# A change to a kernel

A Trainium2 kernel in Tile for eight cores. Each change is traced through the code before it is run; then its result is given, and at the end why.

## The inputs

From the reference program:

~~~python
kernel_name = 'mk_xattn_seq_d2_seqx_r8_9d7c83'
~~~

The reference program's inputs, by name, type and shape, before any split over the cores:

~~~text
x: bfloat16 [32, 64, 128]
ctx_768: bfloat16 [32, 64, 96]
L0_xattn_Wq1: bfloat16 [128, 1024]
L0_xattn_Wk1: bfloat16 [128, 1024]
L0_xattn_Wv1: bfloat16 [128, 1024]
L0_xattn_Wo1: bfloat16 [1024, 128]
L0_xattn_bo1: bfloat16 [128]
L0_xattn_Wq2: bfloat16 [128, 1024]
L0_xattn_Wk2: bfloat16 [96, 1024]
L0_xattn_Wv2: bfloat16 [96, 1024]
L0_xattn_Wo2: bfloat16 [1024, 128]
L0_xattn_bo2: bfloat16 [128]
L0_xattn_Wp: bfloat16 [128, 1024]
L0_xattn_bp: bfloat16 [1024]
L0_xattn_Wf: bfloat16 [512, 128]
L0_xattn_bf: bfloat16 [128]
L0_xattn_g1: bfloat16 [128]
L0_xattn_b1: bfloat16 [128]
L0_xattn_g2: bfloat16 [128]
L0_xattn_b2: bfloat16 [128]
L0_xattn_g3: bfloat16 [128]
L0_xattn_b3: bfloat16 [128]
L1_xattn_Wq: bfloat16 [128, 128]
L1_xattn_bq: bfloat16 [128]
L1_xattn_Wk: bfloat16 [96, 128]
L1_xattn_bk: bfloat16 [128]
L1_xattn_Wv: bfloat16 [96, 128]
L1_xattn_bv: bfloat16 [128]
L1_xattn_Wo: bfloat16 [128, 128]
L1_xattn_bo: bfloat16 [128]
L1_xattn_ln_g: bfloat16 [128]
L1_xattn_ln_b: bfloat16 [128]
L1_xattn_W1: bfloat16 [128, 512]
L1_xattn_b1: bfloat16 [512]
L1_xattn_W2: bfloat16 [512, 128]
L1_xattn_b2: bfloat16 [128]
~~~

## The kernel

This version passes the check below. Lines that stand in the diff are not repeated here, as marked.

~~~python
import concourse.bass as bass
from concourse import mybir
BF = mybir.dt.bfloat16
F32 = mybir.dt.float32
ALU = mybir.AluOpType
ACT = mybir.ActivationFunctionType
AX = mybir.AxisListType
PSUM = bass.MemoryType.PSUM
CORES = ("core_a", "core_b", "hbm")
# ... lines 10 to 15 stand in the diff
    I = ins
    x_in = I["x"][:, :, :].rearrange("b s d -> (b s) d").rearrange("(t p) d -> p t d", p=128)
    c_in = I["ctx_768"][:, :, :].rearrange("b s d -> (b s) d").rearrange("(t p) d -> p t d", p=128)
    PE, AC, DV = mybir.EngineType.PE, mybir.EngineType.Activation, mybir.EngineType.DVE
    with (
# ... lines 21 to 28 stand in the diff
        def load(shape, src, nm, eng=nc.sync):
            t = wp.tile(shape, BF, name=nm)
            eng.dma_start(out=t[:], in_=src)
            return t
        def w2(key, r, c, nm):
            return load([r, c], I[key][:, :], nm)
        def wch(key, n, nm):
            return load([128, n, 128], I[key][:, :].rearrange("(c p) d -> p c d", p=128), nm)
        def row(t, r, off, key):
            n = I[key].shape[0]
            nc.sync.dma_start(out=t[r : r + 1, off : off + n], in_=I[key][:].unsqueeze(0))
        ident = wp.tile([128, 128], BF, name="ident")
        p1r = wp.tile([2, 128], BF, name="p1r")
        p2r = wp.tile([7, 128], BF, name="p2r")
        br = wp.tile([128, 2176], BF, name="br")
        BO = {}
        off = 0
        for key, n in (("L0_xattn_bo1", 128), ("L0_xattn_bo2", 128), ("L0_xattn_bp", 1024), ("L0_xattn_bf", 128), ("L1_xattn_bo", 128), ("L1_xattn_b1", 512), ("L1_xattn_b2", 128)):
            BO[key] = off
            off += n
# ... lines 49 to 78 stand in the diff
        brow("L0_xattn_bf")
        Wq = w2("L1_xattn_Wq", 128, 128, "Wq")
        Wo = w2("L1_xattn_Wo", 128, 128, "Wo")
        brow("L1_xattn_bo")
        W1 = w2("L1_xattn_W1", 128, 512, "W1")
        brow("L1_xattn_b1")
        W2 = wch("L1_xattn_W2", 4, "W2")
        brow("L1_xattn_b2")
        epst = wp.tile([128, 1], F32, name="epst")
        nc.vector.memset(epst[:], EPS)
        ind = wp.tile([128, 2], BF, name="ind")
        nc.vector.memset(ind[:], 0.0)
        nc.vector.memset(ind[0:64, 0:1], 1.0)
        nc.vector.memset(ind[64:128, 1:2], 1.0)
        e0 = wp.tile([128, 128], BF, name="e0")
        nc.vector.memset(e0[:], 0.0)
        nc.vector.memset(e0[0:1, :], 1.0)
        ctxT = ap.tile([97, 256], BF, name="ctxT")
        nc.vector.memset(ctxT[96:97, :], 1.0)
        kmask = wp.tile([128, 16], F32, name="kmask")
        nc.gpsimd.memset(kmask[:], 1.0)
        nc.gpsimd.affine_select(out=kmask[:], in_=kmask[:], compare_op=ALU.is_ge, fill=0.0, base=0, pattern=[[-8, 16]], channel_multiplier=1)
        nc.gpsimd.affine_select(out=kmask[:], in_=kmask[:], compare_op=ALU.is_ge, fill=0.0, base=7, pattern=[[8, 16]], channel_multiplier=-1)
        v1 = ap.tile([128, 4, 8, 2, 9], BF, name="v1")
        nc.gpsimd.memset(v1[:], 0.0)
        nc.gpsimd.memset(v1[0:64, :, :, 0, 8:9], 1.0)
        nc.gpsimd.memset(v1[64:128, :, :, 1, 8:9], 1.0)
        def big(nm):
            return pb.tile([128, 512], F32, name=nm, tag="b")
        def small(nm, shape, dt=F32):
            return psm.tile(shape, dt, name=nm, tag="s")
        mm = nc.tensor.matmul
        def scopy(o, i):
            nc.scalar.copy(o, i)
        def vcopy(o, i):
# ... lines 114 to 245 stand in the diff
                f = lo + 128 * c
                mm(ps[:, 128 * c : 128 * c + 128], br[:, bo + f : bo + f + 128], e0[:], start=(c == 0), stop=False, skip_group_check=True)
            for c in range(4):
# ... lines 249 to 457 stand in the diff
        for p in range(2):
            nc.sync.dma_start(out=o4[p], in_=every[p][:].rearrange("p r t f -> p r (t f)"))
~~~

## The check

Each version is built for the chip and then run in the instruction-level simulator with its race detector on. The run must end, and the outputs must be finite and agree with the reference within bounds. A version can fail by a data race, a semaphore race, a deadlock, NaN or inf, wrong values, a read of memory that it has not written, or a refusal by the build. The simulator fills memory that was never written with NaN and refuses most reads of bytes that still belong to an earlier tile. Tile gives a tile its slot at its first write; tiles of one tag take their slots in the order in which the code first writes them, while other ready work may be reordered; a deadlock over slots is found when the kernel is built.

## Change 1, to the kernel above

~~~diff
--- before.py
+++ after.py
@@ -10,6 +10,31 @@
 EPS = 1e-5
 def input_shard_spec():
     return {"x": (CORES, None, None), "ctx_768": (CORES, None, None)}
+ORDER = """
+ln0a:D ctx:P ectx:A prm1:P ln0b:A eprm1:D 0.2.K1:P 0.2.K0:P 0.2.eK1:D 1.2.K0:P 0.2.eK0:A 1.2.K1:P 0.0.L3:D
+1.2.eK0:A 1.0.L3:D 0.0.TR:P 1.2.eK1:D 1.0.TR:P 1.0.H:D 0.0.H:D 1.1.Q0:P 1.1.K1:P 1.1.eQ0:A 1.1.Q1:P 1.1.eK1:D
+0.1.Q1:P 1.1.eQ1:A 0.1.K1:P 0.1.eQ1:D 0.1.Q0:P 0.1.eK1:A 1.1.T1:P 0.1.eQ0:D 1.1.S1:P 0.1.T1:P 1.1.M1:D 0.1.S1:P
+1.1.K0:P 0.1.M1:D 0.1.K0:P 1.1.eK0:A 0.1.V0:P 0.1.eK0:D 1.1.V0:P 0.1.eV0:A 1.1.T0:P 1.1.eV0:D 0.1.S0:P 1.1.S0:P
+0.1.M0:D 1.1.B1:P 1.1.V1:P 1.1.X1:A 1.1.M0:D 0.1.V1:P 0.1.B1:P 1.1.eV1:A 0.1.eV1:D 1.1.B0:P 0.1.X1:A 0.1.T0:P
+1.1.O1:P 1.1.X0:A 0.1.B0:P 1.1.eO1:D 0.1.O1:P 0.1.X0:A 1.1.O0:P 0.1.eO1:D 1.1.U0:P 1.1.eO0:A k1:P 1.1.U1:P
+1.1.C0:D 0.1.O0:P ek1:D 1.1.R0:P 1.1.C1:D 0.1.eO0:A 0.1.U0:P 1.1.N0:D 1.1.Wb:P 0.1.U1:P 1.1.R1:P 0.1.C0:D
+0.2.V0:P 0.1.C1:D 0.1.R0:P 1.1.N1:D 0.2.eV0:A 1.1.W0:P 0.1.N0:D 0.1.Wb:P 1.1.W1:P 0.1.R1:P 1.1.xb:A 1.1.L1:D
+0.1.W0:P 0.1.N1:D 1.1.L2:A 0.2.V1:P 1.2.V0:P 1.1.L3:D 0.2.eV1:A 0.1.W1:P 1.2.eV0:D prm2:P 1.2.V1:P 0.1.xb:A
+eprm2:D 0.1.L1:D 1.1.TR:P 1.2.eV1:A 1.1.H:D 0.1.L2:A 1.2.Q0:P 0.1.L3:D 1.2.Q1:P 1.2.eQ0:A v1:P 1.2.eQ1:D
+0.1.TR:P 1.2.S0:P ev1:D 1.2.T1:P 1.2.S1:P 0.1.H:D 1.2.T0:P 1.2.M0:D 0.2.Q0:P 0.2.Q1:P 1.2.M1:D 0.2.eQ0:A
+1.2.B0:P 0.2.eQ1:D 1.2.B1:P 1.2.X0:A 0.2.S0:P 1.2.X1:A 0.2.T0:P 0.2.M0:D 0.2.S1:P 1.2.O0:P 0.2.M1:D 0.2.T1:P
+1.2.eO0:A 0.2.B0:P 1.2.O1:P 0.2.X0:A 0.2.B1:P 1.2.eO1:D 1.2.U0:P 0.2.X1:A 1.2.U1:P 0.2.U0:P 0.2.O0:P 1.2.C0:D
+0.2.C0:D 1.2.C1:D 1.2.R0:P 0.2.eO0:A 1.2.R1:P 1.2.N0:D 0.2.R0:P 1.2.Wb:P 1.2.N1:D 0.2.U1:P 0.2.O1:P 1.2.W0:P
+0.2.C1:D 0.2.eO1:A 0.2.N0:D 0.2.R1:P 0.2.Wb:P 0.2.N1:D 1.2.W1:P 0.2.W0:P 1.2.xb:A 1.2.L1:D 0.2.W1:P 1.2.L2:A
+0.2.L1:D 0.2.xb:A 1.2.L3:D 0.2.L2:A 1.2.TR:P PG1:A 0.2.L3:D 1.2.H:D 0.2.TR:P 1.3.GA:P 0.2.H:D 0.3.GA:P 1.3.G1:A
+1.3.G0:A 0.3.AA:P 0.3.G0:A 1.3.Xb:P 0.3.G1:A 1.3.AA:P 0.3.Y0:D PE1:A 0.3.Y1:D 0.3.Xb:P 0.3.X0_:P 1.3.Y0:D
+0.3.X1_:P 1.3.Y1:D 1.3.X0_:P 0.3.eX:D 1.3.X1_:P 0.3.QP:P 1.3.eX:A 0.3.eQ:D 1.3.QP:P 0.3.S0:P 1.3.eQ:D 0.3.T:P
+0.3.M0:D 1.3.S0:P 1.3.S1:P 1.3.M0:D 0.3.B0:P 1.3.T:P 0.3.X0:A 1.3.M1:D 0.3.S1:P 1.3.B0:P 0.3.M1:D 0.3.O0:P
+1.3.B1:P 1.3.X0:A 0.3.B1:P 1.3.X1:A 1.3.O0:P 0.3.X1:A 1.3.O1:P 1.3.rc:D 0.3.O1:P 1.3.on:D 0.3.rc:D 1.3.TO:P
+0.3.on:D 1.3.eT:A 0.3.TO:P 1.3.OP:P 0.3.eT:A 1.3.L1:D 0.3.OP:P 0.3.L1:D 1.3.L2:A 0.3.L2:A 1.3.L3:D PG2:A
+0.3.L3:D 1.3.TR:P 1.3.H:D 0.3.TR:P 1.3.HP:P 0.3.H:D 0.3.HP:P 1.3.J0:A 1.3.J1:A 0.3.PR:P 0.3.J1:A 0.3.J0:A
+1.3.PR:P 0.3.Y20:P 1.3.Y20:P 0.3.Y21:P 1.3.Y21:P 0.3.ey:A 1.3.ey:D
+"""
 def kernel(tc, ins, outs):
     nc = tc.nc
     out = outs[0][:, :, :].rearrange("b s d -> (b s) d")
@@ -21,8 +46,8 @@
         tc.tile_pool(name="w", bufs=1) as wp,
         tc.tile_pool(name="a", bufs=1) as ap,
         tc.tile_pool(name="t", bufs=2) as tp,
-        tc.tile_pool(name="ps", bufs=5, space=PSUM) as pb,
-        tc.tile_pool(name="pss", bufs=3, space=PSUM) as psm,
+        tc.tile_pool(name="ps", bufs=6, space=PSUM) as pb,
+        tc.tile_pool(name="pss", bufs=2, space=PSUM) as psm,
         tc.manual_schedule(engines={PE, AC, DV}),
     ):
         nc.scalar.preload_act_table_set("natural_log_exp_and_others")
@@ -49,30 +74,31 @@
         def brow(key):
             row(br, 0, BO[key], key)
         xs0 = load([128, 2, 128], x_in, "x0")
+        for t, r, keys in ((p1r, 0, ("g1", "b1")),):
+            for i, key in enumerate(keys):
+                nc.gpsimd.dma_start(out=t[i : i + 1, :], in_=I["L0_xattn_" + key][:].unsqueeze(0))
         nc.gpsimd.memset(ident[:], 0.0)
         nc.gpsimd.affine_select(out=ident[:], in_=ident[:], compare_op=ALU.not_equal, fill=1.0, base=0, pattern=[[-1, 128]], channel_multiplier=1)
-        nc.gpsimd.dma_start(out=p1r[0:1, :], in_=I["L0_xattn_g1"][:].unsqueeze(0))
-        nc.gpsimd.dma_start(out=p1r[1:2, :], in_=I["L0_xattn_b1"][:].unsqueeze(0))
-        nc.gpsimd.memset(br[:], 0.0)
         ctx = load([128, 2, 96], c_in, "ctx")
         Wk2 = w2("L0_xattn_Wk2", 96, 1024, "Wk2")
         Wq1 = w2("L0_xattn_Wq1", 128, 1024, "Wq1")
         Wk1 = w2("L0_xattn_Wk1", 128, 1024, "Wk1")
+        Wv1 = w2("L0_xattn_Wv1", 128, 1024, "Wv1")
         Wk = wp.tile([97, 128], BF, name="Wk")
         nc.sync.dma_start(out=Wk[0:96, :], in_=I["L1_xattn_Wk"][:, :])
         row(Wk, 96, 0, "L1_xattn_bk")
-        Wv1 = w2("L0_xattn_Wv1", 128, 1024, "Wv1")
         Wv2 = w2("L0_xattn_Wv2", 96, 1024, "Wv2")
-        brow("L0_xattn_bo1")
-        Wo1 = wch("L0_xattn_Wo1", 8, "Wo1")
-        for i, key in enumerate(("L0_xattn_g2", "L0_xattn_b2", "L0_xattn_g3", "L0_xattn_b3", "L1_xattn_ln_g", "L1_xattn_ln_b", "L1_xattn_bq")):
-            row(p2r, i, 0, key)
-        Wq2 = w2("L0_xattn_Wq2", 128, 1024, "Wq2")
         Wv = wp.tile([97, 128], BF, name="Wv")
         nc.sync.dma_start(out=Wv[0:96, :], in_=I["L1_xattn_Wv"][:, :])
         row(Wv, 96, 0, "L1_xattn_bv")
+        Wo1 = wch("L0_xattn_Wo1", 8, "Wo1")
+        nc.gpsimd.memset(br[:], 0.0)
+        nc.gpsimd.dma_start(out=br[0:1, BO["L0_xattn_bo1"] : BO["L0_xattn_bo1"] + 128], in_=I["L0_xattn_bo1"][:].unsqueeze(0))
+        for i, key in enumerate(("L0_xattn_g2", "L0_xattn_b2", "L0_xattn_g3", "L0_xattn_b3", "L1_xattn_ln_g", "L1_xattn_ln_b", "L1_xattn_bq")):
+            nc.gpsimd.dma_start(out=p2r[i : i + 1, :], in_=I[key][:].unsqueeze(0))
+        Wq2 = w2("L0_xattn_Wq2", 128, 1024, "Wq2")
+        Wo2 = wch("L0_xattn_Wo2", 8, "Wo2")
         brow("L0_xattn_bo2")
-        Wo2 = wch("L0_xattn_Wo2", 8, "Wo2")
         Wp = w2("L0_xattn_Wp", 128, 1024, "Wp")
         brow("L0_xattn_bp")
         Wf = wch("L0_xattn_Wf", 4, "Wf")
@@ -114,132 +140,225 @@
             nc.vector.tensor_copy(o, i)
         prm = wp.tile([128, 9], F32, name="prm")
         G1, B1, G2, B2, G3, B3, G4, B4, BQ = [prm[:, i : i + 1] for i in range(9)]
-        def params(rows, n, at):
-            tps = small("tpr", [128, n], BF)
-            nc.tensor.transpose(tps[:], rows[:], ident[0:n, 0:n])
-            nc.vector.tensor_copy(prm[:, at : at + n], tps[:])
-        def ctx_t(t):
-            ct = small("ct", [96, 128], BF)
-            nc.tensor.transpose(ct[:], ctx[:, t, :], ident[:])
-            scopy(ctxT[0:96, 128 * t : 128 * t + 128], ct[:])
-        def ln_stats(src, nm):
-            st = tp.tile([128, 6], F32, name="st" + nm)
+        X = {}
+        STEP = {}
+        cp = {"A": scopy, "D": vcopy}
+        def step(name):
+            def reg(f):
+                STEP[name] = f
+                return f
+            return reg
+        def tmp(nm, shape, dt=BF):
+            X["count"] = X.get("count", 0) + 1
+            return ap.tile(shape, dt, name=f"{nm}_{X['count']}")
+        def par_rows(par):
+            return slice(64 * par, 64 * par + 64)
+        def bn(src, nm):
+            st = tmp("st" + nm, [128, 6], F32)
             nc.vector.bn_stats(st[:], src)
-            mv = tp.tile([128, 2], F32, name="mv" + nm)
+            mv = tmp("mv" + nm, [128, 2], F32)
             nc.vector.bn_aggr(mv[:], st[:])
-            rs = tp.tile([128, 1], F32, name="rs" + nm)
+            return mv
+        def rstd(mv, nm):
+            rs = tmp("rs" + nm, [128, 1], F32)
             nc.scalar.activation(rs[:], mv[:, 1:2], ACT.Ln, bias=epst[:])
-            rq = tp.tile([128, 1], F32, name="rq" + nm)
+            rq = tmp("rq" + nm, [128, 1], F32)
             nc.scalar.activation(rq[:], rs[:], ACT.Exp, scale=-0.5)
-            return mv, rq
-        def ln_norm(src, s, nm):
-            mv, rq = s
-            xn = tp.tile([128, 128], BF, name="xn" + nm)
-            nc.vector.tensor_scalar(xn[:], src, mv[:, 0:1], rq[:], ALU.subtract, ALU.mult)
-            return xn
-        def ln_t(xn, g, b, nm):
-            tr = small("tr" + nm, [128, 128], BF)
-            nc.tensor.transpose(tr[:], xn[:], ident[:])
-            hT = tp.tile([128, 128], BF, name="hT" + nm)
-            nc.vector.tensor_scalar(hT[:], tr[:], g, b, ALU.mult, ALU.add)
-            return hT
-        def proj_heads(W, rhs, nm, evac):
-            t = tp.tile([128, 8, 128], BF, name=nm)
-            for h in range(2):
-                ps = big(nm + "p")
-                for j in range(4):
-                    c = 4 * h + j
-                    mm(ps[:, 128 * j : 128 * j + 128], W[:, 128 * c : 128 * c + 128], rhs, start=True, stop=True)
-                evac[h](t[:, 4 * h : 4 * h + 4, :], ps[:].rearrange("p (j t) -> p j t", j=4))
-            return t
-        def proj_v(W, hT, nm, evac):
-            t = tp.tile([128, 2, 512], BF, name=nm)
-            Wr = W[:, :].rearrange("p (j a d) -> p a j d", a=2, d=64)
-            for b in range(2):
-                ps = big(nm + "p")
+            return rq
+        def ln_rest(q, src, g, b):
+            def l3(e):
+                X[q + "xn"] = xn = tmp("xn", [128, 128])
+                nc.vector.tensor_scalar(xn[:], src(), X[q + "mv"][:, 0:1], X[q + "rq"][:], ALU.subtract, ALU.mult)
+            def tr(e):
+                X[q + "tr"] = t = small("tr", [128, 128], BF)
+                nc.tensor.transpose(t[:], X[q + "xn"][:], ident[:])
+            def h(e):
+                X[q + "h"] = hT = tmp("hT", [128, 128])
+                nc.vector.tensor_scalar(hT[:], X[q + "tr"][:], g, b, ALU.mult, ALU.add)
+            STEP[q + "L3"], STEP[q + "TR"], STEP[q + "H"] = l3, tr, h
+        @step("ln0a")
+        def _(e):
+            for p in "01":
+                X[p + ".0.mv"] = bn(xs0[:, int(p), :], "0")
+        @step("ln0b")
+        def _(e):
+            for p in "01":
+                X[p + ".0.rq"] = rstd(X[p + ".0.mv"], "0")
+        @step("ctx")
+        def _(e):
+            X["ct"] = ct = small("ct", [96, 256], BF)
+            for t in range(2):
+                nc.tensor.transpose(ct[:, 128 * t : 128 * t + 128], ctx[:, t, :], ident[:])
+        @step("ectx")
+        def _(e):
+            scopy(ctxT[0:96, :], X["ct"][:])
+        def params(nm, rows, n, at):
+            def a(e):
+                X[nm] = t = small("tpr", [128, n], BF)
+                nc.tensor.transpose(t[:], rows[:], ident[0:n, 0:n])
+            def b(e):
+                vcopy(prm[:, at : at + n], X[nm][:])
+            STEP[nm], STEP["e" + nm] = a, b
+        params("prm1", p1r, 2, 0)
+        params("prm2", p2r, 7, 2)
+        km = ap.tile([128, 2, 8, 256], BF, name="km")
+        @step("k1")
+        def _(e):
+            X["k1"] = t = small("k1ps", [128, 256])
+            mm(t[:], Wk[:], ctxT[:], start=True, stop=True)
+        @step("ek1")
+        def _(e):
+            k1 = ap.tile([128, 256], BF, name="k1")
+            vcopy(k1[:], X["k1"][:])
+            for j in range(8):
                 for par in range(2):
-                    mm(ps[64 * par : 64 * par + 64, :].rearrange("p (j d) -> p j d", j=8), hT[:, 64 * b : 64 * b + 64], Wr[:, par], start=True, stop=True)
-                evac[b](t[:, b, :], ps[:])
-            return t
-        def row_max(S, nm):
-            n = tp.tile([128, 2, 8], BF, name="nm" + nm)
+                    h = 2 * j + par
+                    nc.gpsimd.tensor_scalar(km[:, par, j, :], k1[:], kmask[:, h : h + 1], None, ALU.mult)
+        @step("v1")
+        def _(e):
+            X["v1"] = t = small("v1ps", [128, 4, 64])
+            Wvr = Wv[:, :].rearrange("p (j a d) -> p a j d", a=2, d=8)
+            for b in range(4):
+                for par in range(2):
+                    mm(t[par_rows(par), b, :].rearrange("p (j d) -> p j d", j=8), ctxT[:, 64 * b : 64 * b + 64], Wvr[:, par], start=True, stop=True)
+        @step("ev1")
+        def _(e):
             for par in range(2):
-                nc.vector.tensor_reduce(n[:, par, :], S[par][:].rearrange("p (j k) -> p j k", j=8), axis=AX.X, op=ALU.max, negate=True)
-            return n
-        def sub_exp(ST, n, scale, nm):
-            P = tp.tile([128, 8, 128], BF, name="P" + nm)
-            for h in range(2):
-                for jj in range(4):
-                    j = 4 * h + jj
+                r = par_rows(par)
+                vcopy(v1[r, :, :, par, 0:8], X["v1"][r].rearrange("p b (j d) -> p b j d", j=8))
+        def heads(q, nm, W, rhs):
+            X[q + nm] = None
+            def make(h):
+                def a(e):
+                    X[q + nm + "p" + str(h)] = ps = big(nm + "p")
+                    for j in range(4):
+                        c = 4 * h + j
+                        mm(ps[:, 128 * j : 128 * j + 128], W[:, 128 * c : 128 * c + 128], rhs(), start=True, stop=True)
+                def b(e):
+                    if X[q + nm] is None:
+                        X[q + nm] = tmp(nm, [128, 8, 128])
+                    cp[e](X[q + nm][:, 4 * h : 4 * h + 4, :], X[q + nm + "p" + str(h)][:].rearrange("p (j t) -> p j t", j=4))
+                STEP[q + nm + str(h)], STEP[q + "e" + nm + str(h)] = a, b
+            make(0)
+            make(1)
+        def values(q, W, hT):
+            X[q + "V"] = None
+            Wr = W.rearrange("p (j a d) -> p a j d", a=2, d=64)
+            def make(b_):
+                def a(e):
+                    X[q + "Vp" + str(b_)] = ps = big("Vp")
                     for par in range(2):
-                        mm(ST[h][64 * par : 64 * par + 64, 128 * jj : 128 * jj + 128], n[:, par, j : j + 1].broadcast_to([128, 64]), ident[:], start=False, stop=True, skip_group_check=True)
-                nc.scalar.activation(P[:, 4 * h : 4 * h + 4, :], ST[h][:].rearrange("p (j t) -> p j t", j=4), ACT.Exp, scale=scale)
-            return P
-        class Attn:
-            def __init__(s, p, nm, Wo_t, bo, resid):
-                s.p, s.nm, s.Wo, s.bo, s.resid = p, nm, Wo_t, BO[bo], resid
-            def s(s):
-                S = [big("S" + s.nm) for _ in range(2)]
-                QT, KT = s.Q, s.K
-                for j in range(8):
-                    for b in range(2):
+                        mm(ps[par_rows(par), :].rearrange("p (j d) -> p j d", j=8), hT()[:, 64 * b_ : 64 * b_ + 64], Wr[:, par], start=True, stop=True)
+                def b(e):
+                    if X[q + "V"] is None:
+                        X[q + "V"] = tmp("V", [128, 2, 512])
+                    cp[e](X[q + "V"][:, b_, :], X[q + "Vp" + str(b_)][:])
+                STEP[q + "V" + str(b_)], STEP[q + "eV" + str(b_)] = a, b
+            make(0)
+            make(1)
+        def softmax_steps(q, scale, tiled):
+            X[q + "n"] = X[q + "P"] = None
+            def make(h):
+                def m(e):
+                    if X[q + "n"] is None:
+                        X[q + "n"] = tmp("nm", [128, 2, 8])
+                    nc.vector.tensor_reduce(X[q + "n"][:, :, 4 * h : 4 * h + 4], X[q + "S"][h][:].rearrange("p (a j k) -> p a j k", a=2, j=4), axis=AX.X, op=ALU.max, negate=True)
+                def bc(e):
+                    n, ST = X[q + "n"], X[q + "T"][h]
+                    for jj in range(4):
+                        j = 4 * h + jj
                         for par in range(2):
-                            r = slice(64 * par, 64 * par + 64)
-                            tk = slice(64 * b, 64 * b + 64)
-                            mm(S[par][64 * b : 64 * b + 64, 64 * j : 64 * j + 64], QT[r, j, tk], KT[r, j, tk], start=True, stop=True)
-                s.n = row_max(S, s.nm)
-            def st(s):
-                QT, KT = s.Q, s.K
-                s.ST = ST = [big("ST" + s.nm) for _ in range(2)]
-                for h, par in ((0, 0), (1, 1), (1, 0), (0, 1)):
+                            r = par_rows(par)
+                            if tiled:
+                                for b in range(2):
+                                    c = 128 * jj + 64 * b
+                                    mm(ST[r, c : c + 64], n[r, b, j : j + 1].broadcast_to([64, 64]), ident[r, r], start=False, stop=True, skip_group_check=True)
+                            else:
+                                mm(ST[r, 128 * jj : 128 * jj + 128], n[:, par, j : j + 1].broadcast_to([128, 64]), ident[:], start=False, stop=True, skip_group_check=True)
+                def ex(e):
+                    if X[q + "P"] is None:
+                        X[q + "P"] = tmp("P", [128, 8, 128])
+                    nc.scalar.activation(X[q + "P"][:, 4 * h : 4 * h + 4, :], X[q + "T"][h][:].rearrange("p (j t) -> p j t", j=4), ACT.Exp, scale=scale)
+                STEP[q + f"M{h}"], STEP[q + f"B{h}"], STEP[q + f"X{h}"] = m, bc, ex
+            make(0)
+            make(1)
+        def attention(q, K, Wo_t, bo, resid, g, b_):
+            QK = lambda: (X[q + "Q"], K())
+            def make_s(h):
+                def s_(e):
+                    X.setdefault(q + "S", [None, None])[h] = S = big("S")
+                    QT, KT = QK()
+                    for jj in range(4):
+                        for b in range(2):
+                            for par in range(2):
+                                r, tk, c = par_rows(par), par_rows(b), 256 * b + 64 * jj
+                                mm(S[r, c : c + 64], QT[r, 4 * h + jj, tk], KT[r, 4 * h + jj, tk], start=True, stop=True)
+                def t_(e):
+                    X.setdefault(q + "T", [None, None])[h] = ST = big("T")
+                    QT, KT = QK()
+                    for jj in range(4):
+                        for b in range(2):
+                            for par in range(2):
+                                r, tk, c = par_rows(par), par_rows(b), 128 * jj + 64 * b
+                                mm(ST[r, c : c + 64], KT[r, 4 * h + jj, tk], QT[r, 4 * h + jj, tk], start=(jj == 0 and b == 0), stop=False, skip_group_check=True)
+                STEP[q + f"S{h}"], STEP[q + f"T{h}"] = s_, t_
+            make_s(0)
+            make_s(1)
+            softmax_steps(q, 0.125, True)
+            def make(h):
+                def u(e):
+                    if h == 0:
+                        X[q + "sm"] = small("sm", [128, 8, 2])
+                    for j in range(4 * h, 4 * h + 4):
+                        mm(X[q + "sm"][:, j, :], X[q + "P"][:, j, :], ind[:], start=True, stop=True)
+                def c(e):
+                    if h == 0:
+                        X[q + "rb"] = tmp("rb", [128, 8, 2])
+                    with nc.allow_low_precision(reason="softmax denominators feed a bf16 matmul"):
+                        nc.vector.reciprocal(X[q + "rb"][:, 4 * h : 4 * h + 4, :], X[q + "sm"][:, 4 * h : 4 * h + 4, :])
+                def o(e):
+                    X[q + f"O{h}"] = O = big("O")
+                    V, P = X[q + "V"], X[q + "P"]
                     for jj in range(4):
                         j = 4 * h + jj
                         for b in range(2):
-                            r = slice(64 * par, 64 * par + 64)
-                            tk = slice(64 * b, 64 * b + 64)
-                            mm(ST[h][r, 128 * jj + 64 * b : 128 * jj + 64 * b + 64], KT[r, j, tk], QT[r, j, tk], start=(jj == 0 and b == 0), stop=False, skip_group_check=True)
-            def mb(s):
-                s.P = sub_exp(s.ST, s.n, 0.125, s.nm)
-            def av(s):
-                P, V = s.P, s.V
-                sm = small("sm" + s.nm, [128, 8, 2])
-                for j in range(8):
-                    mm(sm[:, j, :], P[:, j, :], ind[:], start=True, stop=True)
-                s.rb = tp.tile([128, 8, 2], BF, name="rb" + s.nm)
-                with nc.allow_low_precision(reason="softmax denominators feed a bf16 matmul"):
-                    nc.vector.reciprocal(s.rb[:], sm[:])
-                O = [big("O" + s.nm) for _ in range(2)]
-                for h, par in ((0, 0), (1, 1), (1, 0), (0, 1)):
-                    r = slice(64 * par, 64 * par + 64)
-                    for jj in range(4):
-                        j = 4 * h + jj
-                        for b in range(2):
-                            mm(O[h][r, 128 * jj + 64 * b : 128 * jj + 64 * b + 64], V[r, b, 64 * j : 64 * j + 64], P[r, j, 64 * b : 64 * b + 64], start=True, stop=True)
-                s.Os = []
-                for h in range(2):
-                    Os = tp.tile([128, 512], BF, name=f"Os{h}" + s.nm)
-                    scopy(Os[:], O[h][:])
-                    s.Os.append(Os)
-            def norm(s):
-                s.On = tp.tile([128, 8, 128], BF, name="On" + s.nm)
-                for h in range(2):
-                    R = big("R" + s.nm)
+                            for par in range(2):
+                                r = par_rows(par)
+                                mm(O[r, 128 * jj + 64 * b : 128 * jj + 64 * b + 64], V[r, b, 64 * j : 64 * j + 64], P[r, j, 64 * b : 64 * b + 64], start=True, stop=True)
+                def eo(e):
+                    X[q + f"Os{h}"] = Os = tmp(f"Os{h}", [128, 512])
+                    cp[e](Os[:], X[q + f"O{h}"][:])
+                def rr(e):
+                    X[q + f"R{h}"] = R = big("R")
                     for jj in range(4):
                         for par in range(2):
-                            mm(R[64 * par : 64 * par + 64, 128 * jj : 128 * jj + 128], s.rb[:, 4 * h + jj, par : par + 1].broadcast_to([128, 64]), ident[:], start=True, stop=True)
-                    nc.vector.tensor_tensor(s.On[:, 4 * h : 4 * h + 4, :].rearrange("p j t -> p (j t)"), R[:], s.Os[h][:], ALU.mult)
-            def wo(s):
-                s.xo = xo = small("xo" + s.nm, [128, 128])
-                mm(xo[:], e0[:], br[:, s.bo : s.bo + 128], start=True, stop=False)
-                mm(xo[:], ident[:], s.resid, start=False, stop=False)
-                for j in range(8):
-                    mm(xo[:], s.On[:, j, :], s.Wo[:, j, :], start=False, stop=(j == 7))
-                s.stt = ln_stats(xo[:], s.nm)
-            def ln(s, g, b):
-                xn = ln_norm(s.xo[:], s.stt, s.nm)
-                s.xb = tp.tile([128, 128], BF, name="xb" + s.nm)
-                scopy(s.xb[:], s.xo[:])
-                s.h = ln_t(xn, g, b, s.nm)
+                            mm(R[par_rows(par), 128 * jj : 128 * jj + 128], X[q + "rb"][:, 4 * h + jj, par : par + 1].broadcast_to([128, 64]), ident[:], start=True, stop=True)
+                def nn(e):
+                    X[q + f"On{h}"] = On = tmp(f"On{h}", [128, 4, 128])
+                    nc.vector.tensor_tensor(On[:].rearrange("p j t -> p (j t)"), X[q + f"R{h}"][:], X[q + f"Os{h}"][:], ALU.mult)
+                def w(e):
+                    for jj in range(4):
+                        mm(X[q + "xo"][:], X[q + f"On{h}"][:, jj, :], Wo_t[:, 4 * h + jj, :], start=False, stop=(h == 1 and jj == 3))
+                for k, f in (("U", u), ("C", c), ("O", o), ("eO", eo), ("R", rr), ("N", nn), ("W", w)):
+                    STEP[q + k + str(h)] = f
+            make(0)
+            make(1)
+            @step(q + "Wb")
+            def _(e):
+                X[q + "xo"] = xo = small("xo", [128, 128])
+                mm(xo[:], e0[:], br[:, BO[bo] : BO[bo] + 128], start=True, stop=False)
+                mm(xo[:], ident[:], resid(), start=False, stop=False)
+            @step(q + "L1")
+            def _(e):
+                X[q + "mv"] = bn(X[q + "xo"][:], "")
+            @step(q + "L2")
+            def _(e):
+                X[q + "rq"] = rstd(X[q + "mv"], "")
+            @step(q + "xb")
+            def _(e):
+                X[q + "xb"] = xb = tmp("xb", [128, 128])
+                cp[e](xb[:], X[q + "xo"][:])
+            ln_rest(q, lambda: X[q + "xo"][:], g, b_)
         def ff(W, hT, lo, bo, nm):
             ps = big(nm)
             for c in range(4):
@@ -249,209 +368,147 @@
                 f = lo + 128 * c
                 mm(ps[:, 128 * c : 128 * c + 128], W[:, f : f + 128], hT, start=False, stop=True, skip_group_check=True)
             return ps
-        class Tail:
-            def __init__(s, p):
-                s.p = p
-            def ff1(s, hT, x2b):
-                s.x2b = x2b
-                s.ga = ff(Wp, hT, 512, BO["L0_xattn_bp"], "ga")
-                s.aa = ff(Wp, hT, 0, BO["L0_xattn_bp"], "aa")
-            def gelu(s):
-                gs = tp.tile([128, 512], BF, name="gs")
-                nc.scalar.activation(gs[:], s.ga[:], ACT.Gelu)
-                s.u = tp.tile([128, 4, 128], BF, name="u")
-                nc.vector.tensor_tensor(s.u[:].rearrange("p c t -> p (c t)"), s.aa[:], gs[:], ALU.mult)
-            def ff2(s):
+        def tail(p):
+            q, a2 = f"{p}.3.", f"{p}.2."
+            tk0 = 128 * p
+            @step(q + "GA")
+            def _(e):
+                X[q + "GA"] = ff(Wp, X[a2 + "h"][:], 512, BO["L0_xattn_bp"], "ga")
+            @step(q + "AA")
+            def _(e):
+                X[q + "AA"] = ff(Wp, X[a2 + "h"][:], 0, BO["L0_xattn_bp"], "aa")
+            def make(h):
+                cs = slice(256 * h, 256 * h + 256)
+                def g(e):
+                    X[q + f"gs{h}"] = gs = tmp(f"gs{h}", [128, 256])
+                    nc.scalar.activation(gs[:], X[q + "GA"][:, cs], ACT.Gelu)
+                def y(e):
+                    X[q + f"u{h}"] = u = tmp(f"u{h}", [128, 2, 128])
+                    nc.vector.tensor_tensor(u[:].rearrange("p c t -> p (c t)"), X[q + "AA"][:, cs], X[q + f"gs{h}"][:], ALU.mult)
+                def xx(e):
+                    for c in range(2):
+                        mm(X[q + "xT"][:], Wf[:, 2 * h + c, :], X[q + f"u{h}"][:, c, :], start=False, stop=(h == 1 and c == 1))
+                def s(e):
+                    if h == 0:
+                        X[q + "S"] = [None, None]
+                    X[q + "S"][h] = S = big("S")
+                    for b in range(2):
+                        t = tk0 + 64 * b
+                        mm(S[par_rows(b), :].rearrange("p (a j k) -> p a j k", a=2, j=4), X[q + "Q"][:, par_rows(b)], km[:, :, 4 * h : 4 * h + 4, t : t + 64], start=True, stop=True)
+                def o(e):
+                    if h == 0:
+                        X[q + "o3"] = small("o3", [128, 8, 18])
+                    for j in range(4 * h, 4 * h + 4):
+                        for b in range(2):
+                            mm(X[q + "o3"][par_rows(b), j, :], X[q + "P"][:, j, par_rows(b)], v1[:, 2 * p + b, j, :, :].rearrange("p a d -> p (a d)"), start=True, stop=True)
+                def jg(e):
+                    X[q + f"hs{h}"] = hs = tmp(f"hs{h}", [128, 2, 128])
+                    nc.scalar.activation(hs[:].rearrange("p c t -> p (c t)"), X[q + "HP"][:, cs], ACT.Gelu)
+                def y2(e):
+                    for c in range(2):
+                        mm(X[q + "yp"][:], X[q + f"hs{h}"][:, c, :], W2[:, 2 * h + c, :], start=False, stop=(h == 1 and c == 1))
+                for k, f in (("G", g), ("Y", y), ("S", s), ("O", o), ("J", jg), ("Y2", y2)):
+                    STEP[q + k + str(h)] = f
+                STEP[q + f"X{h}_"] = xx
+            make(0)
+            make(1)
+            @step(q + "Xb")
+            def _(e):
                 o = BO["L0_xattn_bf"]
-                xT = small("xT", [128, 128])
+                X[q + "xT"] = xT = small("xT", [128, 128])
                 mm(xT[:], br[:, o : o + 128], e0[:], start=True, stop=False)
-                mm(xT[:], s.x2b[:], ident[:], start=False, stop=False)
-                for c in range(4):
-                    mm(xT[:], Wf[:, c, :], s.u[:, c, :], start=False, stop=(c == 3))
-                x3T = tp.tile([128, 128], BF, name="x3T")
-                vcopy(x3T[:], xT[:])
-                s.x3T = x3T
-            def q(s):
-                qp = small("qp", [128, 128])
-                mm(qp[:], Wq[:], s.x3T[:], start=True, stop=True)
-                s.Q = tp.tile([128, 128], BF, name="Q3")
-                nc.vector.tensor_scalar(s.Q[:], qp[:], BQ, None, ALU.add)
-            def s_(s):
-                p, q = s.p, s.Q
-                S = [big("S3") for _ in range(2)]
-                for par in range(2):
-                    for b in range(2):
-                        mm(S[par][64 * b : 64 * b + 64, :].rearrange("p (j k) -> p j k", j=8), q[:, 64 * b : 64 * b + 64], km[:, par, :, 128 * p + 64 * b : 128 * p + 64 * b + 64], start=True, stop=True)
-                s.n = row_max(S, "3")
-            def st(s):
-                p, q = s.p, s.Q
-                s.ST = [big("ST3") for _ in range(2)]
+                mm(xT[:], X[a2 + "xb"][:], ident[:], start=False, stop=False)
+            @step(q + "eX")
+            def _(e):
+                X[q + "x3T"] = t = tmp("x3T", [128, 128])
+                cp[e](t[:], X[q + "xT"][:])
+            @step(q + "QP")
+            def _(e):
+                X[q + "qp"] = qp = small("qp", [128, 128])
+                mm(qp[:], Wq[:], X[q + "x3T"][:], start=True, stop=True)
+            @step(q + "eQ")
+            def _(e):
+                X[q + "Q"] = t = tmp("Q3", [128, 128])
+                nc.vector.tensor_scalar(t[:], X[q + "qp"][:], BQ, None, ALU.add)
+            @step(q + "T")
+            def _(e):
+                X[q + "T"] = ST = [big("T") for _ in range(2)]
                 for j in range(8):
                     for b in range(2):
                         for par in range(2):
-                            c = 128 * (j % 4) + 64 * b
-                            mm(s.ST[j // 4][64 * par : 64 * par + 64, c : c + 64], km[:, par, j, 128 * p + 64 * b : 128 * p + 64 * b + 64], q[:, 64 * b : 64 * b + 64], start=(j % 4 == 0 and b == 0), stop=False, skip_group_check=True)
-            def mb(s):
-                s.P = sub_exp(s.ST, s.n, 8.0**-0.5, "3")
-            def av(s):
-                p = s.p
-                o3 = small("o3", [128, 8, 18])
-                for j in range(8):
-                    for b in range(2):
-                        mm(o3[64 * b : 64 * b + 64, j, :], s.P[:, j, 64 * b : 64 * b + 64], v1[:, 2 * p + b, j, :, :].rearrange("p a d -> p (a d)"), start=True, stop=True)
-                o3r = o3[:].rearrange("p j (a d) -> p (j a) d", a=2)
-                rc = tp.tile([128, 16, 1], F32, name="rc")
-                nc.vector.reciprocal(rc[:], o3r[:, :, 8:9])
-                s.on = tp.tile([128, 16, 8], BF, name="on3")
-                nc.vector.tensor_tensor(s.on[:], o3r[:, :, 0:8], rc[:].broadcast_to([128, 16, 8]), ALU.mult)
-            def wo(s):
-                tr = small("tro", [128, 128], BF)
-                nc.tensor.transpose(tr[:], s.on[:].rearrange("p h d -> p (h d)"), ident[:])
-                s.oT = tp.tile([128, 128], BF, name="oT")
-                vcopy(s.oT[:], tr[:])
-                s.op = op = small("op", [128, 128])
+                            c, t = 128 * (j % 4) + 64 * b, tk0 + 64 * b
+                            mm(ST[j // 4][par_rows(par), c : c + 64], km[:, par, j, t : t + 64], X[q + "Q"][:, par_rows(b)], start=(j % 4 == 0 and b == 0), stop=False, skip_group_check=True)
+            softmax_steps(q, 8.0**-0.5, False)
+            @step(q + "rc")
+            def _(e):
+                X[q + "rc"] = rc = tmp("rc", [128, 16, 1], F32)
+                nc.vector.reciprocal(rc[:], X[q + "o3"][:].rearrange("p j (a d) -> p (j a) d", a=2)[:, :, 8:9])
+            @step(q + "on")
+            def _(e):
+                X[q + "on"] = on = tmp("on3", [128, 16, 8])
+                nc.vector.tensor_tensor(on[:], X[q + "o3"][:].rearrange("p j (a d) -> p (j a) d", a=2)[:, :, 0:8], X[q + "rc"][:].broadcast_to([128, 16, 8]), ALU.mult)
+            @step(q + "TO")
+            def _(e):
+                X[q + "to"] = t = small("tro", [128, 128], BF)
+                nc.tensor.transpose(t[:], X[q + "on"][:].rearrange("p h d -> p (h d)"), ident[:])
+            @step(q + "eT")
+            def _(e):
+                X[q + "oT"] = t = tmp("oT", [128, 128])
+                cp[e](t[:], X[q + "to"][:])
+            @step(q + "OP")
+            def _(e):
                 bo = BO["L1_xattn_bo"]
+                X[q + "op"] = op = small("op", [128, 128])
                 mm(op[:], e0[:], br[:, bo : bo + 128], start=True, stop=False)
-                mm(op[:], s.oT[:], Wo[:], start=False, stop=True)
-                s.stt = ln_stats(op[:], "4")
-            def ln(s):
-                xn = ln_norm(s.op[:], s.stt, "4")
-                s.h = ln_t(xn, G4, B4, "4")
-            def w1(s):
-                s.hp = ff(W1, s.h[:], 0, BO["L1_xattn_b1"], "hp")
-            def pre(s):
-                s.yp = yp = small("yp", [128, 128])
-                b2, bo, bf_ = BO["L1_xattn_b2"], BO["L1_xattn_bo"], BO["L0_xattn_bf"]
-                mm(yp[:], e0[:], br[:, b2 : b2 + 128], start=True, stop=False)
-                mm(yp[:], e0[:], br[:, bo : bo + 128], start=False, stop=False)
-                mm(yp[:], e0[:], br[:, bf_ : bf_ + 128], start=False, stop=False)
-                mm(yp[:], ident[:], s.x2b[:], start=False, stop=False)
+                mm(op[:], X[q + "oT"][:], Wo[:], start=False, stop=True)
+            @step(q + "L1")
+            def _(e):
+                X[q + "mv"] = bn(X[q + "op"][:], "")
+            @step(q + "L2")
+            def _(e):
+                X[q + "rq"] = rstd(X[q + "mv"], "")
+            ln_rest(q, lambda: X[q + "op"][:], G4, B4)
+            @step(q + "HP")
+            def _(e):
+                X[q + "HP"] = ff(W1, X[q + "h"][:], 0, BO["L1_xattn_b1"], "hp")
+            @step(q + "PR")
+            def _(e):
+                X[q + "yp"] = yp = small("yp", [128, 128])
+                for i, k in enumerate(("L1_xattn_b2", "L1_xattn_bo", "L0_xattn_bf")):
+                    mm(yp[:], e0[:], br[:, BO[k] : BO[k] + 128], start=(i == 0), stop=False)
+                mm(yp[:], ident[:], X[a2 + "xb"][:], start=False, stop=False)
                 for c in range(4):
-                    mm(yp[:], s.u[:, c, :], Wf[:, c, :], start=False, stop=False)
-                mm(yp[:], s.oT[:], Wo[:], start=False, stop=False)
-            def gelu4(s):
-                s.hs = tp.tile([128, 4, 128], BF, name="hs")
-                nc.scalar.activation(s.hs[:].rearrange("p c t -> p (c t)"), s.hp[:], ACT.Gelu)
-            def fin(s):
-                for c in range(4):
-                    mm(s.yp[:], s.hs[:, c, :], W2[:, c, :], start=False, stop=(c == 3))
-                s.y = tp.tile([128, 128], BF, name="y")
-                vcopy(s.y[:], s.yp[:])
-        K2, V2 = [None] * 2, [None] * 2
-        km = ap.tile([128, 2, 8, 256], BF, name="km")
-        def k1_proj():
-            k1ps = small("k1ps", [128, 256])
-            mm(k1ps[:], Wk[:], ctxT[:], start=True, stop=True)
-            k1 = ap.tile([128, 256], BF, name="k1")
-            vcopy(k1[:], k1ps[:])
-            for j in range(8):
-                for par in range(2):
-                    h = 2 * j + par
-                    nc.gpsimd.tensor_scalar(km[:, par, j, :], k1[:], kmask[:, h : h + 1], None, ALU.mult)
-        def v1_proj():
-            v1ps = small("v1ps", [128, 4, 64])
-            Wvr = Wv[:, :].rearrange("p (j a d) -> p a j d", a=2, d=8)
-            for b in range(4):
-                for par in range(2):
-                    mm(v1ps[64 * par : 64 * par + 64, b, :].rearrange("p (j d) -> p j d", j=8), ctxT[:, 64 * b : 64 * b + 64], Wvr[:, par], start=True, stop=True)
-            for par in range(2):
-                r = slice(64 * par, 64 * par + 64)
-                vcopy(v1[r, :, :, par, 0:8], v1ps[r].rearrange("p b (j d) -> p b j d", j=8))
-        def k2(p, evac):
-            K2[p] = proj_heads(Wk2, ctxT[0:96, 128 * p : 128 * p + 128], "K2", evac)
-        def v2(p, evac):
-            V2[p] = proj_v(Wv2[0:96, :], ctxT[0:96, 128 * p : 128 * p + 128], "V2", evac)
-        A1, B1_ = [Attn(p, "1", Wo1, "L0_xattn_bo1", xs0[:, p, :]) for p in range(2)]
-        SS, VV, SV, VS = [scopy, scopy], [vcopy, vcopy], [scopy, vcopy], [vcopy, scopy]
-        sA = ln_stats(xs0[:, 0, :], "0")
-        sB = ln_stats(xs0[:, 1, :], "0")
-        ctx_t(0)
-        ctx_t(1)
-        nA = ln_norm(xs0[:, 0, :], sA, "0")
-        nB = ln_norm(xs0[:, 1, :], sB, "0")
-        params(p1r, 2, 0)
-        hA = ln_t(nA, G1, B1, "0")
-        k2(0, SV)
-        A1.Q = proj_heads(Wq1, hA[:], "Q1", SS)
-        A1.K = proj_heads(Wk1, hA[:], "K1", VV)
-        hB = ln_t(nB, G1, B1, "0")
-        k1_proj()
-        A1.s()
-        A1.st()
-        B1_.Q = proj_heads(Wq1, hB[:], "Q1", SS)
-        A1.V = proj_v(Wv1, hA, "V1", SS)
-        A1.mb()
-        B1_.K = proj_heads(Wk1, hB[:], "K1", VV)
-        A1.av()
-        B1_.s()
-        B1_.st()
-        A1.norm()
-        B1_.V = proj_v(Wv1, hB, "V1", SS)
-        params(p2r, 7, 2)
-        B1_.mb()
-        A1.wo()
-        k2(1, SS)
-        B1_.av()
-        A1.ln(G2, B2)
-        A2 = Attn(0, "2", Wo2, "L0_xattn_bo2", A1.xb[:])
-        A2.Q, A2.K = proj_heads(Wq2, A1.h[:], "Q2", SS), K2[0]
-        B1_.norm()
-        A2.s()
-        A2.st()
-        v2(0, SS)
-        B1_.wo()
-        A2.V = V2[0]
-        A2.mb()
-        B1_.ln(G2, B2)
-        B2a = Attn(1, "2", Wo2, "L0_xattn_bo2", B1_.xb[:])
-        A2.av()
-        B2a.Q, B2a.K = proj_heads(Wq2, B1_.h[:], "Q2", SS), K2[1]
-        A2.norm()
-        B2a.s()
-        B2a.st()
-        v2(1, SS)
-        A2.wo()
-        B2a.V = V2[1]
-        B2a.mb()
-        A2.ln(G3, B3)
-        B2a.av()
-        v1_proj()
-        B2a.norm()
-        B2a.wo()
-        TA, TB = Tail(0), Tail(1)
-        TA.ff1(A2.h[:], A2.xb)
-        B2a.ln(G3, B3)
-        TA.gelu()
-        TB.ff1(B2a.h[:], B2a.xb)
-        TB.gelu()
-        TA.ff2()
-        TA.q()
-        TB.ff2()
-        TA.s_()
-        TA.st()
-        TB.q()
-        TA.mb()
-        TB.s_()
-        TB.st()
-        TA.av()
-        TB.mb()
-        TA.wo()
-        TB.av()
-        TA.ln()
-        TB.wo()
-        TA.w1()
-        TB.ln()
-        TA.gelu4()
-        TA.pre()
-        TB.w1()
-        TA.fin()
-        TB.gelu4()
-        TB.pre()
-        TB.fin()
+                    mm(yp[:], X[q + f"u{c // 2}"][:, c % 2, :], Wf[:, c, :], start=False, stop=False)
+                mm(yp[:], X[q + "oT"][:], Wo[:], start=False, stop=False)
+            @step(q + "ey")
+            def _(e):
+                X[q + "y"] = y = tmp("y", [128, 128])
+                cp[e](y[:], X[q + "yp"][:])
+        for p in range(2):
+            s = str(p)
+            toks = slice(128 * p, 128 * p + 128)
+            ln_rest(s + ".0.", lambda p=p: xs0[:, p, :], G1, B1)
+            q1, q2 = s + ".1.", s + ".2."
+            h0 = lambda s=s: X[s + ".0.h"][:]
+            cT = lambda toks=toks: ctxT[0:96, toks]
+            heads(q1, "Q", Wq1, h0)
+            heads(q1, "K", Wk1, h0)
+            values(q1, Wv1[:, :], h0)
+            attention(q1, lambda q=q1: X[q + "K"], Wo1, "L0_xattn_bo1", lambda p=p: xs0[:, p, :], G2, B2)
+            heads(q2, "Q", Wq2, lambda q=q1: X[q + "h"][:])
+            heads(q2, "K", Wk2, cT)
+            values(q2, Wv2[:, :], cT)
+            attention(q2, lambda q=q2: X[q + "K"], Wo2, "L0_xattn_bo2", lambda q=q1: X[q + "xb"][:], G3, B3)
+            tail(p)
+        for nm, tab in (("PG1", "gelu_and_others"), ("PE1", "natural_log_exp_and_others"), ("PG2", "gelu_and_others")):
+            STEP[nm] = lambda e, tab=tab: nc.scalar.preload_act_table_set(tab)
+        for tok in ORDER.split():
+            nm, e = tok.split(":")
+            STEP[nm](e)
         every = [ap.tile([32, 8, 4, 128], BF, name=f"every{p}") for p in range(2)]
         with tc.collective(replica_groups=[list(range(8))], shared_outs=[e[:] for e in every], sems=2) as cc:
-            for p, T in enumerate((TA, TB)):
-                cc.remote_dma_broadcast_einops(every[p][:], T.y[:], remote_sem=cc.sems[p], repeat="R (p t) f -> S p R t f", sizes={"t": 4})
+            for p, T in enumerate(("0", "1")):
+                cc.remote_dma_broadcast_einops(every[p][:], X[T + ".3.y"][:], remote_sem=cc.sems[p], repeat="R (p t) f -> S p R t f", sizes={"t": 4})
             for p in range(2):
                 cc.wait_inc(cc.sems[p], 16, acquire=[every[p][:]])
         o4 = out.rearrange("(r h p t) f -> h p r (t f)", h=2, p=32, t=4)
~~~

### Trace

1. Hunks in order.
 - `ORDER`: a string of `name:engine` tokens that now fixes emission order.
 - Pools: `ps` goes 5→6 and `pss` 3→2, so tags `b`/`s` hold 6+2 = 8 banks.
 - Loads: `p2r` and the `bo1` row move to `nc.gpsimd.dma_start`; `memset(br)` moves later; weights are reordered.
 - Body: classes become `STEP` closures over dict `X`. Temporaries come from `tmp` in pool `ap` (bufs=1) under counted names.
 - Attention: `S` is split by head half with layout `256*b + 64*jj`, `n` is indexed `[row, b, j]`, and the broadcast is tiled.
 - Tail: `S` is `[b rows, (a j k)]`, GELUs are halved, and three table preloads are added.
 - Collective: the source becomes `X[T + ".3.y"]`.

2. PSUM capacity. Every tile fits one 2 KiB bank: `big` is 512 F32 = 2048 B, and the largest `small` is `[128, 256]` F32 = 1024 B. Eight banks is exactly the 16 KiB partition. The build has room.

3. Can tag `s` with two slots deadlock? The test is live tiles in emitted order.
 - `ctx` 1, `ectx` 0, `prm1` 1, `eprm1` 0; `0.0.TR` and `1.0.TR` 2, two `H` 0.
 - `1.1.U0` 1, `k1` 2, `ek1` 1, `1.1.C1` 0, `0.1.U0` 1, `1.1.Wb` 2, `0.1.C1` 1, `0.1.Wb` 2.
 - `1.1.L3` 1, `prm2` 2, `eprm2` 1, `1.1.TR` 2, `1.1.H` 1, `0.1.L3` 0, `v1` 1, `0.1.TR` 2, `ev1` 1, `0.1.H` 0.
 - `1.2.U0` 1, `0.2.U0` 2, `1.2.C1` 1, `1.2.Wb` 2, `0.2.C1` 1, `0.2.Wb` 2, `1.2.L3` 1, `1.2.TR` 2, `0.2.L3` 1, `1.2.H` 0, `0.2.TR` 1, `0.2.H` 0.
 - Tail: `1.3.Xb` 1, `0.3.Xb` 2, `0.3.eX` 1, `0.3.QP` 2, `1.3.eX` 1, `0.3.eQ` 0, `1.3.QP` 1, `1.3.eQ` 0, `0.3.O0` 1, `1.3.O0` 2, `1.3.on` 1, `1.3.TO` 2, `0.3.on` 1, `1.3.eT` 0, `0.3.TO` 1, `1.3.OP` 2, `0.3.eT` 1, `0.3.OP` 2, two `L3` 0, then one `TR` at a time, and `PR`, `PR` 2.
 The count never exceeds two, and each release is emitted before the allocation that needs it.

4. The same count for tag `b` with six slots.
 - Projections hold at most 2 up to `0.1.eK1`. Then `1.1.T1` 2, `0.1.eQ0` 1, `1.1.S1` 2, `0.1.T1` 3, `1.1.M1` 2, `0.1.S1` 3, `1.1.K0` 4, `0.1.M1` 3, `0.1.K0` 4, `1.1.eK0` 3.
 - `V0`s hold 4. `1.1.T0` with `1.1.eV0` leaves 3, `0.1.S0` 4, `1.1.S0` 5, `0.1.M0` 4, `1.1.V1` 5, `1.1.X1` 4, falling afterwards.
 - Layer 2: `1.2.S0` 1, `T1` 2, `S1` 3, `T0` 4, `M0` 3, `0.2.Q0` 4, `0.2.Q1` 5, `1.2.M1` 4, then down; later at most 3.
 - Tail: `0.3.S0` 1, `0.3.T` 3, `0.3.M0` 2, `1.3.S0`/`S1` 4, `1.3.M0` 3, `1.3.T` 5, `0.3.X0` 4, `1.3.M1` 3, `0.3.S1` 4, `0.3.M1` 3.
 The peak is five of six. No cycle over slots.

5. Is anything read before its step? `1.1.T1` follows `1.1.eQ1` and `1.1.eK1` and reads `4 * h + jj`, indices 4..7 only. `1.1.T0` follows `eQ0` and `eK0`. `1.1.B1` follows `M1`. `1.1.O1` follows both `eV` steps and `X1`. `0.2.R1` follows `0.2.C1`; `0.2.W1` follows `0.2.N1`. `1.1.H` reads `G2, B2` after `eprm2`. `1.3.S0` follows `1.3.eQ` and `ek1`; `0.3.O1` follows `0.3.X1`. `0.3.Y20` and `Y21` follow `J1` and `J0`. Steps that create on `h == 0` (`U`, `C`, tail `S`, `O`) have half 0 first in all stages. `P` and `n` are created by whichever half comes first, and each reader takes only its own half until both exist. Closed.

6. Closures: late binding is a risk in `for p in range(2)`. The lambdas carry `p=p`, `s=s`, `toks=toks`, `q=q1`, `q=q2`, and the rest are parameters of functions such as `heads`, `values`, `attention` or `tail`. `X[q + "S"]` and `X[q + "T"]` use distinct prefixes per stage. Closed.

7. Attention layout. `S[r, c : c + 64]` with `r = par_rows(par)`, `c = 256*b + 64*jj` puts query tokens in rows 64·par, and b selects the column half. Last trip jj=3, b=1: columns 448..511, in the bank. The reduce reads `(a j k)` with a=b and writes `n[:, b, 4h..4h+3]`. `bc` multiplies `n[r, b, j]` (64×64 broadcast) by `ident[r, r]`, giving each output row the value n[t] for query t, added at `128*jj + 64*b` in rows par, where `t_` wrote [key, query]. The axes agree.

8. Accumulation flags. `start=(jj == 0 and b == 0)` fires once for par 0 and once for par 1. The Trainium skill's PSUM page says a first-matmul flag clears bits for the bank times the quadrants written, so each par clears only its own half. Later columns overwrite, and `bc` with `start=False` adds. `sm`'s `start=True` in `U1` clears bits, not the data of half 0.

9. Row tiles: par 0 and par 1 now alternate inside one bank in `s_`, `t_`, `bc` and `o`. Is that a bank collision? Par 0 uses rows 0–63 and output partitions 0–63; par 1 uses 64–127 for both. The PSUM page measures the error for different row tiles on one bank × quadrant, and these quadrants are disjoint. It also quotes a vendor sentence forbidding different row tiles in one bank at once, so some risk stays. The old sequence `(1, 1), (1, 0)` also went from one row tile to the other within `ST[1]` with no wait, so a bank-wide detector rule would have met it there.

10. Cross-engine bank sharing: `0.2.C0` on DVE against `0.2.U1` on PE, and `xb` on ScalarE beside `L1` on DVE. Each pair shares one tile, and the framework serialises same-bank pairs of two engines within a tensor. No unordered pair.

11. Tail `S`: the output view is `[64, 2, 4, 64]` and `km[:, :, 4h : 4h+4, t : t+64]` has the same free shape, 512 elements. The largest t is 128+64 = 192, end 256. `n` is indexed by par with rows over all 128 tokens, and `bc` with `tiled=False` reads `n[:, par, j]` against full `ident`. Consistent.

12. Loads: `memset(br)` is emitted before the `bo1` DMA and before every `brow`. `p1r` rows 0..1 and `p2r` rows 0..6 are all filled before `prm1` and `prm2`. `Wv2[:, :]` has 96 rows, matching `ctxT[0:96]`.

13. SBUF: each attention adds about 13 KiB ×4, the tails about 7 KiB ×2, the weights roughly 30 KiB, `km` 8, `every` 16. Near 120 KiB, far from 208.

14. ScalarE tables: only the four `G` steps lie between `PG1` and `PE1`, and the Ln/Exp of both `L2` precede `PG2`. The ScalarE page puts copy in every set, so `eX` and `ey` are covered.

15. Weighing: slot counts close at 2 of 2 and 5 of 6, all reads follow their writers, and the layout algebra agrees. The riskiest new access is the alternating `S[r, c : c + 64]` writes into one bank, closed by `r = par_rows(par)`, which keeps the quadrants disjoint. The forecast is a pass.

Verdict before the run: it passes the check (chance of passing: 88 in 100).

### Result

The version passed the check.

## Why change 1 passed

A near version deadlocked:

~~~text
concourse.bass_interp.DeadlockException: Deadlock detected!
Tile K_274 (needed by I-275, InstTensorCopy from kernel.py::139) is waiting for a slot of tag 'K' (without tag= or offset=, a tile's tag is its name) of pool 't' (bufs=2); all of that tag's slots are held by K_229, K_244.
Tile Vp_300 (needed by I-301, InstMatmult from kernel.py::249) is waiting for a slot of tag 'b' of pool 'ps' (bufs=6); all of that tag's slots are held by Kp_262, Kp_269, Kp_288, Qp_276, Qp_282, Vp_295.
If the tiles on a line above must be live at the same time, raise bufs= for their tag or give some of them another tag.
[cut]
~~~

From that version to this one (the hunks that bear on the fault; 6 others are left out):

~~~diff
--- before.py
+++ after.py
@@ -149,5 +150,6 @@
             return reg
         def tmp(nm, shape, dt=BF):
-            return tp.tile(shape, dt, name=nm)
+            X["count"] = X.get("count", 0) + 1
+            return ap.tile(shape, dt, name=f"{nm}_{X['count']}")
         def par_rows(par):
             return slice(64 * par, 64 * par + 64)
~~~

The place most exposed is the lifetime of the temporaries. `ORDER` emits the layer-2 key projections first, so both `0.2` and `1.2` K tiles are filled early and stay live until their `S` and `T` steps. Layer 1 then needs two more K tiles.

In the near version `tmp` was `tp.tile(shape, dt, name=nm)`. All four shared tag `K` with two slots. The message says so: `K_274`, needed by a tensor copy, waits while `K_229` and `K_244` hold both slots. The near version's `ORDER` is not printed, so their stages cannot be read off. In the `ORDER` above, the first two K tiles are those of `0.2` and `1.2`, and their readers come after `1.1.T1`, PE work that needs the third tile. The second line is the backlog: six projection results (three `Kp`, two `Qp`, one `Vp`) fill tag `b`, and `Vp_300` waits.

Here `tmp` adds `X["count"]` to the name and allocates from `ap`, so each temporary has a tag of its own. The printed order alone would not cure it: `0.2.eK1` and `1.2.eK0` precede `1.1.eK1`, the third K tile. The deciding rule, in the message, is that a tile's tag is its name where neither `tag=` nor `offset=` is given. The deadlock was found at build time, so no program reached a chip.

The trace in hindsight. The forecast was right. Steps 3 and 4 decided it: recounted, tag `s` peaks at 2 of 2 and tag `b` at 5 of 6. Step 5 adds the order of writes before reads. 

Step 1 noted the counted names in `ap`, and step 13 summed their space, but no step asked whether temporaries sharing a tag would have blocked, which is the risk the near version met. Step 15 ranked the bank alternation first instead.

Step 9 rests partly on a guess about the detector, drawn from the old `(1, 1), (1, 0)` sequence. The pass settles that doubt for the simulator only; the chip was not run.

To carry over. When a fixed issue order moves producers early, count live tiles per tag for SBUF temporaries as well as PSUM, taking the name as the tag where neither `tag=` nor `offset=` is given, and check whether the pool and name give each long-lived tile its own slot.
